# A change to a kernel

A Trainium2 kernel in Tile for eight cores. Each change is traced through the code before it is run; then its result is given, and at the end why.

## The inputs

From the reference program:

~~~python
kernel_name = 'mk_adj_preln_d2_adj_r2_9d2d4d'
~~~

The reference program's inputs, by name, type and shape, before any split over the cores:

~~~text
x: bfloat16 [8192, 128]
adj: bfloat16 [8192, 8192]
L0_gnn_W: bfloat16 [128, 128]
L0_gnn_b: bfloat16 [128]
L1_gnn_w_par: bfloat16 [256]
L1_gnn_b_par: bfloat16 [1]
L1_gnn_w_chi: bfloat16 [256]
L1_gnn_b_chi: bfloat16 [1]
~~~

## The kernel

This version passes the check below.

~~~python
import math
from contextlib import ExitStack
import concourse.bass as bass
from concourse import mybir
from concourse.masks import make_identity
BF = mybir.dt.bfloat16
F32 = mybir.dt.float32
I32 = mybir.dt.int32
AF = mybir.ActivationFunctionType
OP = mybir.AluOpType
ET = mybir.EngineType
GROUPS = [list(range(8))]
def input_shard_spec():
    return {}
def kernel(tc, ins, outs):
    nc = tc.nc
    adj, x = ins["adj"], ins["x"]
    out = outs[0]
    V, A, T_, G, S = nc.vector, nc.scalar, nc.tensor, nc.gpsimd, nc.sync
    with ExitStack() as top:
        ent = top.enter_context
        ent(tc.manual_schedule(engines={ET.PE, ET.Activation, ET.DVE, ET.SP}))
        cst = ent(tc.sbuf_pool(name="cst", bufs=1))
        bigp = ent(tc.sbuf_pool(name="big", bufs=1))
        dram = ent(tc.tile_pool(name="dram", bufs=1, space=bass.MemoryType.DRAM))
        pid = S.partition_id()
        AT = bigp.tile([128, 4, 32, 256], I32, name="AT")
        ATb = AT[:].bitcast(BF)
        t_dram = dram.tile([8, 128, 528], I32, name="t_dram")
        o_dram = dram.tile([8, 128, 1024], BF, name="o_dram")
        stA = ExitStack()
        natp = stA.enter_context(tc.sbuf_pool(name="nat", bufs=4))
        pa = stA.enter_context(tc.sbuf_pool(name="pa", bufs=1))
        accp = stA.enter_context(tc.psum_pool(name="acc0", bufs=1))
        psA = stA.enter_context(tc.psum_pool(name="psA", bufs=1))
        h_all = pa.tile([128, 8, 8, 128], BF, name="h_all")
        dis_all = [pa.tile([16, 128], F32, name=f"dis_all{m}") for m in range(4)]
        c = ent(
            tc.collective(
                replica_groups=GROUPS,
                shared_outs=[h_all[:]] + [d[:] for d in dis_all] + [t_dram[:], o_dram[:]],
                sems=7,
            )
        )
        nat = {}
        def load(n):
            k, pq = divmod(n, 4)
            T = nat[n] = natp.tile([128, 4096], BF, name="T")
            rows = adj[bass.ds(pid * 1024 + (pq * 256 + k * 64), 64), :]
            for p in range(4):
                S.dma_start(
                    out=T[32 * p : 32 * p + 32, :].rearrange("b (g c) -> b g c", c=256),
                    in_=rows.rearrange("(b h) (r p c) -> p b (h r) c", h=2, r=8, p=4)[p],
                )
        apid = A.partition_id()
        xb = cst.tile([128, 8, 128], BF, name="xb")
        xov = x[bass.ds(apid * 1024, 1024), :].rearrange("(p m a e) f -> p a m (e f)", p=4, m=4, a=32, e=2)
        for p in range(4):
            A.dma_start(out=xb[32 * p : 32 * p + 32].rearrange("a (m e) f -> a m (e f)", m=4), in_=xov[p])
        w_nat = cst.tile([128, 128], BF, name="w_nat")
        wsc = cst.tile([128, 4], BF, name="wsc")
        brow = cst.tile([1, 132], BF, name="brow")
        def load_weights():
            A.dma_start(out=w_nat[:], in_=ins["L0_gnn_W"][:, :])
            A.dma_start(out=wsc[:, 0:2], in_=ins["L1_gnn_w_par"][:].rearrange("(h f) -> f h", h=2))
            A.dma_start(out=wsc[:, 2:4], in_=ins["L1_gnn_w_chi"][:].rearrange("(h f) -> f h", h=2))
            A.dma_start(out=brow[:, 0:128], in_=ins["L0_gnn_b"][:].unsqueeze(0))
            A.dma_start(out=brow[:, 128:129], in_=ins["L1_gnn_b_par"][:].unsqueeze(0))
            A.dma_start(out=brow[:, 129:130], in_=ins["L1_gnn_b_chi"][:].unsqueeze(0))
        ident_f = cst.tile([128, 128], F32, name="ident_f")
        make_identity(nc, ident_f[:])
        ident_b = cst.tile([128, 128], BF, name="ident_b")
        V.tensor_copy(out=ident_b[:], in_=ident_f[:])
        sel = cst.tile([128, 32], F32, name="sel")
        V.reduce_sum(out=sel[:], in_=ident_f[:].rearrange("q (p b) -> q b p", p=4), axis=mybir.AxisListType.X)
        ones_row = cst.tile([1, 128], BF, name="ones_row")
        V.memset(ones_row[:], 1.0)
        ep5 = cst.tile([128, 1], F32, name="ep5")
        V.memset(ep5[:], 1e-5)
        x1 = cst.tile([128, 8, 128], F32, name="x1")
        wT = cst.tile([128, 128], BF, name="wT")
        bias_bc = cst.tile([128, 130], F32, name="bias_bc")
        dis_own = cst.tile([128, 8], F32, name="dis_own")
        hT = cst.tile([128, 1024], BF, name="hT")
        wrep = cst.tile([128, 2, 128], BF, name="wrep")
        t_src = cst.tile([128, 528], I32, name="t_src")
        t_own = t_src[:, 0:512].bitcast(BF).rearrange("q (t f) -> q t f", t=8)
        sr_own = t_src[:, 512:528].bitcast(F32).rearrange("q (t c) -> q t c", t=8)
        tT = cst.tile([128, 1024], BF, name="tT")
        h_own = pa.tile([128, 8, 128], BF, name="h_own")
        rs = pa.tile([128, 32], F32, name="rs")
        accs = [accp.tile([128, 512], F32, name=f"acc{h}") for h in range(2)]
        for h in range(2):
            V.memset(accs[h][:], 0.0)
        def trans(n):
            V.transpose(
                out=AT[:, n // 4, :, n % 4 * 64 : n % 4 * 64 + 64].rearrange("q m (b h) -> q h m b", h=2),
                in_=nat[n][:].bitcast(I32).rearrange("q (h m a) -> q h m a", h=2, a=32),
            )
        def rowsum(n, hh, on_dve):
            tin = nat[n][:, hh * 2048 : (hh + 1) * 2048]
            col = rs[:, 2 * n + hh : 2 * n + hh + 1]
            if on_dve:
                jv = natp.tile([128, 2048], BF, name="jv", bufs=1)
                V.tensor_scalar(out=jv[:], in0=tin, scalar1=1.0, scalar2=0.0, op0=OP.mult, op1=OP.add, accum_out=col)
            else:
                ja = natp.tile([128, 2048], BF, name="ja", bufs=1)
                A.activation(out=ja[:], in_=tin, func=AF.Copy, accum_out=col)
        def l0_mm(r, m, e, lo, hi):
            h = lo // 512
            rhs = ATb[:, :, r * 4 + m, :].rearrange("q k (i e) -> q k i e", e=2)
            if hi - lo <= 256:
                rhs = rhs[:, lo // 256, lo % 256 : lo % 256 + hi - lo, e]
            else:
                rhs = rhs[:, lo // 256 : hi // 256, :, e]
            T_.matmul(
                accs[h][:, lo - 512 * h : hi - 512 * h], lhsT=h_all[:, r, m * 2 + e, :], rhs=rhs,
                start=False, stop=False, skip_group_check=True,
            )
        prs, exs = {}, {}
        def chain_a(k, eng):
            pr = prs[k] = psA.tile([128, 2], F32, name="pr", tag="pr")
            for pq in range(4):
                T_.matmul(
                    pr[32 * pq : 32 * pq + 32, :], lhsT=sel[:], rhs=rs[:, k * 8 + pq * 2 : k * 8 + pq * 2 + 2],
                    start=True, stop=True, tile_position=(0, 32 * pq),
                )
            ex = exs[k] = pa.tile([128, 2], F32, name=f"ex{k}")
            eng.tensor_scalar_max(out=ex[:], in0=pr[:], scalar1=2.0**-63)
            A.activation(out=ex[:], in_=ex[:], func=AF.Ln)
            A.activation(out=ex[:], in_=ex[:], func=AF.Exp, scale=-0.5)
        def chain_b(k, eng):
            own = dis_own[:, 2 * k : 2 * k + 2]
            eng.scalar_tensor_tensor(out=own, in0=prs[k][:], scalar=0.0, in1=exs[k][:], op0=OP.is_gt, op1=OP.mult)
            pt2 = psA.tile([2, 128], F32, name="pt2", tag="pt2")
            T_.transpose(pt2[:], own, ident_f[:])
            drow = pa.tile([2, 128], F32, name=f"drow{k}")
            eng.tensor_copy(out=drow[:], in_=pt2[:])
            inc = c.remote_dma_broadcast_einops(
                dis_all[k][:], drow[:], remote_sem=c.sems[k], repeat="R p f -> S (R p) f"
            )
            c.wait_inc(c.sems[k], inc, acquire=[dis_all[k][:]])
        def chain_c(k):
            pd = psA.tile([128, 8, 2], F32, name="pd")
            T_.matmul(
                pd[:].rearrange("q r e -> q (r e)"), lhsT=dis_all[k][:], rhs=ident_f[0:16, 0:16], start=True, stop=True
            )
            dcol = pa.tile([128, 8, 2], F32, name="dcol", bufs=2)
            V.tensor_copy(out=dcol[:], in_=pd[:])
            for r in range(5):
                for e in range(2):
                    hv = h_all[:, r, k * 2 + e, :]
                    V.tensor_scalar_mul(out=hv, in0=hv, scalar1=dcol[:, r, e : e + 1])
            hv = h_all[:, 5:8, k * 2 : k * 2 + 2, :]
            G.tensor_tensor(
                out=hv, in0=hv, in1=dcol[:, 5:8, :].unsqueeze(3).to_broadcast([128, 3, 2, 128]), op=OP.mult
            )
        def xpart(k, lo, hi):
            for m in range(k):
                for r in range(8):
                    for e in range(2):
                        l0_mm(r, m, e, lo, hi)
        def ypart(k, rr=range(8)):
            top_ = (k + 1) * 256
            for h2 in range(k // 2 + 1):
                for r in rr:
                    for e in range(2):
                        l0_mm(r, k, e, h2 * 512, min(top_, h2 * 512 + 512))
        def ln_stats(src, pool, ts, mv, tag):
            st = pool.tile([128, len(ts), 6], F32, name=tag)
            for i, t in enumerate(ts):
                V.bn_stats(out=st[:, i, :], in_=src[:, t, :])
            for i, t in enumerate(ts):
                V.bn_aggr(out=mv[:, t, :], in_=st[:, i, :])
        def start_h():
            mv = pa.tile([128, 8, 2], F32, name="l0mv")
            ln_stats(xb, pa, range(8), mv, "l0st")
            rstd = pa.tile([128, 8], F32, name="l0rstd")
            A.activation(out=rstd[:], in_=mv[:, :, 1], func=AF.Ln, bias=ep5[:])
            A.activation(out=rstd[:], in_=rstd[:], func=AF.Exp, scale=-0.5)
            for t in range(8):
                V.tensor_scalar(
                    out=h_own[:, t, :], in0=xb[:, t, :], scalar1=mv[:, t, 0:1], scalar2=rstd[:, t : t + 1],
                    op0=OP.subtract, op1=OP.mult,
                )
            V.tensor_scalar_max(out=h_own[:], in0=h_own[:], scalar1=0.0)
            inc = c.remote_dma_broadcast_einops(
                h_all[:].rearrange("p r t f -> p r (t f)"), h_own[:].rearrange("p t f -> p (t f)"),
                remote_sem=c.sems[4], repeat="R p f -> S p R f",
            )
            c.wait_inc(c.sems[4], inc, acquire=[h_all[:]])
        def prep_weights():
            p0 = psA.tile([128, 128], BF, name="p0", tag="pr")
            T_.transpose(p0[:], w_nat[:], ident_b[:])
            V.tensor_copy(out=wT[:], in_=p0[:])
            p1 = psA.tile([128, 130], F32, name="p1", tag="pt2")
            T_.matmul(p1[:], lhsT=ones_row[:], rhs=brow[:, 0:130], start=True, stop=True)
            V.tensor_copy(out=bias_bc[:], in_=p1[:])
            for c2 in range(2):
                V.tensor_copy(out=wrep[:, c2, :], in_=wsc[:, 2 * c2 : 2 * c2 + 1].to_broadcast([128, 128]))
            for t in range(8):
                G.tensor_tensor(out=x1[:, t, :], in0=xb[:, t, :], in1=bias_bc[:, 0:128], op=OP.add)
        A.preload_act_table_set("natural_log_exp_and_others")
        start_h()
        for n in range(16):
            k, i = divmod(n, 4)
            load(n)
            if n == 15:
                rowsum(n, 0, False)
                rowsum(n, 1, True)
                trans(n)
            else:
                trans(n)
                rowsum(n, 0, False)
                rowsum(n, 1, n % 2 == 1)
            if n == 3:
                load_weights()
            if n == 6:
                prep_weights()
            if i == 3:
                chain_a(k, V)
                chain_b(k, V)
            if i == 0 and k > 0:
                xpart(k - 1, (k - 1) * 256, k * 256)
            if i == 1 and k > 0:
                chain_c(k - 1)
                if k < 3:
                    ypart(k - 1)
                else:
                    xpart(3, 768, 896)
                    ypart(2, range(0, 5))
        ypart(2, range(5, 8))
        xpart(3, 896, 1024)
        chain_c(3)
        ypart(3)
        A.copy(out=hT[:, 0:512], in_=accs[0][:])
        V.tensor_copy(out=hT[:, 512:1024], in_=accs[1][:])
        stA.close()
        with (
            tc.sbuf_pool(name="pb", bufs=1) as pb,
            tc.psum_pool(name="psB", bufs=1) as psB,
        ):
            pz = [psB.tile([128, 4, 128], F32, name=f"pz{h}") for h in range(2)]
            hTv = hT[:].rearrange("f (m q e) -> f m e q", m=4, e=2)
            mv = pb.tile([128, 8, 2], F32, name="l1mv")
            u = pb.tile([128, 8, 128], F32, name="u")
            sq = pb.tile([128, 8, 128], F32, name="sq")
            ss = pb.tile([128, 8], F32, name="ss")
            for h in range(2):
                ts = range(4 * h, 4 * h + 4)
                for t in ts:
                    T_.matmul(pz[h][:, t % 4, :], lhsT=hTv[:, t // 2, t % 2, :], rhs=wT[:], start=True, stop=True)
                for t in ts:
                    V.scalar_tensor_tensor(
                        out=x1[:, t, :], in0=pz[h][:, t % 4, :], scalar=dis_own[:, t : t + 1], in1=x1[:, t, :],
                        op0=OP.mult, op1=OP.add,
                    )
                ln_stats(x1, pb, ts, mv, f"l1st{h}")
                for t in ts:
                    V.tensor_scalar(
                        out=u[:, t, :], in0=x1[:, t, :], scalar1=mv[:, t, 0:1], scalar2=0.0,
                        op0=OP.subtract, op1=OP.max,
                    )
                    A.activation(out=sq[:, t, :], in_=u[:, t, :], func=AF.Square, accum_out=ss[:, t : t + 1])
            def small(name, n=8):
                return pb.tile([128, n], F32, name=name)
            lnv, lns, rstd, d, nrm, rn, xc, co = (
                small(s) for s in ("lnv", "lns", "rstd1", "dd", "nrm", "rn", "xc", "co")
            )
            u12, l12, d12 = (small(s, 16) for s in ("u12", "l12", "d12"))
            A.activation(out=lnv[:], in_=mv[:, :, 1], func=AF.Ln, bias=ep5[:])
            A.activation(out=rstd[:], in_=lnv[:], func=AF.Exp, scale=-0.5)
            V.tensor_scalar_max(out=ss[:], in0=ss[:], scalar1=2.0**-63)
            A.activation(out=lns[:], in_=ss[:], func=AF.Ln)
            V.tensor_tensor(out=d[:], in0=lns[:], in1=lnv[:], op=OP.subtract)
            V.tensor_scalar_max(out=d[:], in0=d[:], scalar1=2.0 * math.log(1e-15))
            A.activation(out=nrm[:], in_=d[:], func=AF.Exp, scale=0.5)
            A.activation(out=rn[:], in_=d[:], func=AF.Exp, scale=-0.5)
            V.tensor_scalar_min(out=xc[:], in0=nrm[:], scalar1=1.0 - 1e-7)
            V.tensor_scalar_add(out=u12[:, 0:8], in0=xc[:], scalar1=1.0)
            V.tensor_scalar(out=u12[:, 8:16], in0=xc[:], scalar1=-1.0, scalar2=1.0, op0=OP.mult, op1=OP.add)
            A.activation(out=l12[:], in_=u12[:], func=AF.Ln)
            A.preload_act_table_set("sigmoid_and_others")
            V.tensor_scalar(out=d12[:, 0:8], in0=u12[:, 0:8], scalar1=-1.0, scalar2=1e-30, op0=OP.add, op1=OP.max)
            V.tensor_scalar(out=d12[:, 8:16], in0=u12[:, 8:16], scalar1=-1.0, scalar2=-1e-30, op0=OP.add, op1=OP.min)
            V.reciprocal(out=d12[:], in_=d12[:])
            V.tensor_tensor(out=rn[:], in0=rn[:], in1=rstd[:], op=OP.mult)
            V.tensor_tensor(out=rn[:], in0=rn[:], in1=xc[:], op=OP.mult)
            V.tensor_tensor(out=l12[:], in0=l12[:], in1=d12[:], op=OP.mult)
            V.tensor_tensor(out=co[:], in0=l12[:, 0:8], in1=l12[:, 8:16], op=OP.add)
            V.tensor_scalar(out=co[:], in0=co[:], scalar1=0.5, scalar2=1.0, op0=OP.mult, op1=OP.max)
            V.tensor_tensor(out=co[:], in0=co[:], in1=rn[:], op=OP.mult)
            for t in range(8):
                V.tensor_scalar_mul(out=t_own[:, t, :], in0=u[:, t, :], scalar1=co[:, t : t + 1])
            pt = psB.tile([128, 1024], BF, name="pt")
            ptv = pt[:].rearrange("f (t q) -> f t q", t=8)
            for t in range(8):
                T_.transpose(ptv[:, t, :], t_own[:, t, :], ident_b[:])
            V.tensor_copy(out=tT[:, 0:512], in_=pt[:, 0:512])
            A.copy(out=tT[:, 512:1024], in_=pt[:, 512:1024])
            psr = psB.tile([128, 8, 2], F32, name="psr")
            for t in range(8):
                T_.matmul(psr[:, t, :], lhsT=tT[:, t * 128 : (t + 1) * 128], rhs=wsc[:, 1:4:2], start=True, stop=True)
            for c2 in range(2):
                V.tensor_scalar(
                    out=sr_own[:, :, c2], in0=psr[:, :, c2], scalar1=bias_bc[:, 128 + c2 : 129 + c2], scalar2=None,
                    op0=OP.add,
                )
        inc = c.remote_dma_broadcast_einops(t_dram[:], t_src[:], remote_sem=c.sems[5], repeat="R p f -> S R p f")
        c.wait_inc(c.sems[5], inc, acquire=[t_dram[:]])
        with (
            tc.sbuf_pool(name="pc", bufs=2) as pc,
            tc.psum_pool(name="psC", bufs=1) as psC,
        ):
            a_par = psC.tile([128, 1024], F32, name="a_par")
            a_chi = psC.tile([128, 1024], F32, name="a_chi")
            tpos = tT[:].rearrange("f (m e q) -> f m q e", m=4, e=2)
            trow = tT[:].rearrange("f (m e p a) -> f p m a e", m=4, e=2, p=4)
            for m in range(4):
                T_.matmul(
                    a_par[:, m * 256 : (m + 1) * 256], lhsT=wrep[:, 0, :], rhs=tpos[:, m], start=True, stop=True
                )
            for p in range(4):
                T_.matmul(
                    a_chi[:, p * 256 : (p + 1) * 256], lhsT=wrep[:, 1, :], rhs=trow[:, p], start=True, stop=True
                )
            sup = [psC.tile([128, 512], F32, name=f"sup{h}") for h in range(2)]
            pidv = V.partition_id()
            tls = {}
            def load_t(s):
                tl = tls[s] = pc.tile([128, 528], I32, name="tl", bufs=3)
                S.dma_start(out=tl[:], in_=t_dram[bass.ds((pid + s) % 8, 1)].squeeze(0))
            for s in range(8):
                rk = (pid + s) % 8
                if s == 0:
                    ts_, srs = t_own, sr_own
                else:
                    tl = tls[s]
                    ts_ = tl[:, 0:512].bitcast(BF).rearrange("q (t f) -> q t f", t=8)
                    srs = tl[:, 512:528].bitcast(F32).rearrange("q (t c) -> q t c", t=8)
                rv = ((pidv + s) % 8) * 4
                for m in range(4):
                    Bt = pc.tile([128, 2, 1024], BF, name="Bt", bufs=6)
                    bsrc = adj[bass.ds(rk * 1024, 1024), bass.ds(pid * 1024, 1024)].rearrange(
                        "(p m a e) c -> m p a e c", p=4, m=4, a=32, e=2
                    )[m]
                    for p in range(4):
                        S.dma_start(out=Bt[32 * p : 32 * p + 32], in_=bsrc[p])
                    if m == 3 and s < 7:
                        load_t(s + 1)
                    Sp = pc.tile([128, 1024, 2], BF, name="Sp", bufs=3)
                    Sc = pc.tile([128, 2, 1024], BF, name="Sc", bufs=3)
                    for e in range(2):
                        A.activation(out=Sp[:, :, e], in_=a_par[:], func=AF.Sigmoid, bias=srs[:, m * 2 + e, 0:1])
                    for e in range(2):
                        A.activation(out=Sc[:, e, :], in_=a_chi[:], func=AF.Sigmoid, bias=srs[:, m * 2 + e, 1:2])
                    spv = Sp[:].rearrange("q (k i) e -> q k (i e)", k=4)
                    V.tensor_tensor(
                        out=spv, in0=spv, in1=ATb[:, :, bass.ds(rv + m, 1), :].squeeze(2), op=OP.mult
                    )
                    V.tensor_tensor(out=Sc[:], in0=Sc[:], in1=Bt[:], op=OP.mult)
                    for e in range(2):
                        first = s == 0 and m == 0 and e == 0
                        last = s == 7 and m == 3 and e == 1
                        scv = Sc[:, e, :].rearrange("q (p k w) -> q k p w", p=4, k=4)
                        for h in range(2):
                            T_.matmul(
                                sup[h][:], lhsT=ts_[:, m * 2 + e, :], rhs=Sp[:, h * 512 : (h + 1) * 512, e],
                                start=first, stop=False,
                            )
                        for h in range(2):
                            T_.matmul(
                                sup[h][:], lhsT=ts_[:, m * 2 + e, :], rhs=scv[:, 2 * h : 2 * h + 2],
                                start=False, stop=last,
                            )
            supT = pc.tile([128, 1024], F32, name="supT", bufs=1)
            V.tensor_copy(out=supT[:, 0:512], in_=sup[0][:])
            A.copy(out=supT[:, 512:1024], in_=sup[1][:])
            pdp, psD = pc, psC
            pn = [psD.tile([128, 4, 128], F32, name=f"pn{h}") for h in range(2)]
            sv = supT[:].rearrange("f (m q e) -> f m e q", m=4, e=2)
            ssq = pdp.tile([128, 8], F32, name="ssq", bufs=1)
            sqj = pdp.tile([128, 128], F32, name="sqj", bufs=2)
            for t in range(8):
                T_.transpose(pn[t // 4][:, t % 4, :], sv[:, t // 2, t % 2, :], ident_f[:])
            for t in range(8):
                A.activation(
                    out=sqj[:], in_=pn[t // 4][:, t % 4, :], func=AF.Square, accum_out=ssq[:, t : t + 1]
                )
            nrm = pdp.tile([128, 8], F32, name="nrm2", bufs=1)
            th = pdp.tile([128, 8], F32, name="th2", bufs=1)
            A.activation(out=nrm[:], in_=ssq[:], func=AF.Sqrt)
            V.tensor_scalar_max(out=nrm[:], in0=nrm[:], scalar1=1e-15)
            A.activation(out=th[:], in_=nrm[:], func=AF.Tanh)
            V.reciprocal(out=nrm[:], in_=nrm[:])
            V.tensor_scalar_min(out=th[:], in0=th[:], scalar1=1.0 - 1e-5)
            V.tensor_tensor(out=th[:], in0=th[:], in1=nrm[:], op=OP.mult)
            ob = pdp.tile([128, 8, 128], BF, name="ob", bufs=1)
            for t in range(8):
                V.scalar_tensor_tensor(
                    out=ob[:, t, :], in0=pn[t // 4][:, t % 4, :], scalar=th[:, t : t + 1], in1=x1[:, t, :],
                    op0=OP.mult, op1=OP.add,
                )
            inc = c.remote_dma_broadcast_einops(
                o_dram[:], ob[:].rearrange("q t f -> q (t f)"), remote_sem=c.sems[6], repeat="R p f -> S R p f"
            )
            c.wait_inc(c.sems[6], inc, acquire=[o_dram[:]])
            ov = out[:, :].rearrange("(rp m a e) f -> m rp a (e f)", rp=32, m=4, a=32, e=2)
            iv = o_dram[:].rearrange("r (p a) (m g) -> m (r p) a g", p=4, m=4)
            for m in range(4):
                eng = S if m % 2 == 0 else A
                eng.dma_start(out=ov[m], in_=iv[m])
~~~

## The check

Each version is built for the chip and then run in the instruction-level simulator with its race detector on. The run must end, and the outputs must be finite and agree with the reference within bounds. A version can fail by a data race, a semaphore race, a deadlock, NaN or inf, wrong values, a read of memory that it has not written, or a refusal by the build. The simulator fills memory that was never written with NaN and refuses most reads of bytes that still belong to an earlier tile. Tile gives a tile its slot at its first write; tiles of one tag take their slots in the order in which the code first writes them, while other ready work may be reordered; a deadlock over slots is found when the kernel is built.

## Change 1, to the kernel above

~~~diff
--- before.py
+++ after.py
@@ -75,6 +75,8 @@
         V.reduce_sum(out=sel[:], in_=ident_f[:].rearrange("q (p b) -> q b p", p=4), axis=mybir.AxisListType.X)
         ones_row = cst.tile([1, 128], BF, name="ones_row")
         V.memset(ones_row[:], 1.0)
+        ones_b = cst.tile([128, 1], BF, name="ones_b")
+        V.memset(ones_b[:], 1.0)
         ep5 = cst.tile([128, 1], F32, name="ep5")
         V.memset(ep5[:], 1e-5)
         x1 = cst.tile([128, 8, 128], F32, name="x1")
@@ -118,11 +120,24 @@
                 start=False, stop=False, skip_group_check=True,
             )
         prs, exs = {}, {}
+        def pe_rowsum(k):
+            prs[k] = psA.tile([128, 2], F32, name="pr", tag="pr")
+            for rm in range(32):
+                col = ATb[:, k, rm, :].rearrange("q (w h e) -> q w h e", h=2, e=2)
+                for e in range(2):
+                    T_.matmul(
+                        prs[k][0:96, 1:2], lhsT=col[:, 0:96, 1, e], rhs=ones_b[:],
+                        start=(rm + e == 0), stop=(rm + e == 32),
+                    )
         def chain_a(k, eng):
-            pr = prs[k] = psA.tile([128, 2], F32, name="pr", tag="pr")
+            if k == 3:
+                prs[k] = psA.tile([128, 2], F32, name="pr", tag="pr")
+            pr = prs[k]
             for pq in range(4):
+                w = 1 if (k < 3 and pq < 3) else 2
                 T_.matmul(
-                    pr[32 * pq : 32 * pq + 32, :], lhsT=sel[:], rhs=rs[:, k * 8 + pq * 2 : k * 8 + pq * 2 + 2],
+                    pr[32 * pq : 32 * pq + 32, 0:w], lhsT=sel[:],
+                    rhs=rs[:, k * 8 + pq * 2 : k * 8 + pq * 2 + w],
                     start=True, stop=True, tile_position=(0, 32 * pq),
                 )
             ex = exs[k] = pa.tile([128, 2], F32, name=f"ex{k}")
@@ -147,13 +162,14 @@
             )
             dcol = pa.tile([128, 8, 2], F32, name="dcol", bufs=2)
             V.tensor_copy(out=dcol[:], in_=pd[:])
-            for r in range(5):
+            nv = 5 if k == 3 else 3
+            for r in range(nv):
                 for e in range(2):
                     hv = h_all[:, r, k * 2 + e, :]
                     V.tensor_scalar_mul(out=hv, in0=hv, scalar1=dcol[:, r, e : e + 1])
-            hv = h_all[:, 5:8, k * 2 : k * 2 + 2, :]
+            hv = h_all[:, nv:8, k * 2 : k * 2 + 2, :]
             G.tensor_tensor(
-                out=hv, in0=hv, in1=dcol[:, 5:8, :].unsqueeze(3).to_broadcast([128, 3, 2, 128]), op=OP.mult
+                out=hv, in0=hv, in1=dcol[:, nv:8, :].unsqueeze(3).to_broadcast([128, 8 - nv, 2, 128]), op=OP.mult
             )
         def xpart(k, lo, hi):
             for m in range(k):
@@ -190,7 +206,7 @@
             )
             c.wait_inc(c.sems[4], inc, acquire=[h_all[:]])
         def prep_weights():
-            p0 = psA.tile([128, 128], BF, name="p0", tag="pr")
+            p0 = psA.tile([128, 128], BF, name="p0")
             T_.transpose(p0[:], w_nat[:], ident_b[:])
             V.tensor_copy(out=wT[:], in_=p0[:])
             p1 = psA.tile([128, 130], F32, name="p1", tag="pt2")
@@ -212,7 +228,12 @@
             else:
                 trans(n)
                 rowsum(n, 0, False)
-                rowsum(n, 1, n % 2 == 1)
+                if i == 3:
+                    rowsum(n, 1, True)
+                elif k == 3:
+                    rowsum(n, 1, i == 2)
+                elif i == 2:
+                    pe_rowsum(k)
             if n == 3:
                 load_weights()
             if n == 6:
@@ -246,8 +267,12 @@
             u = pb.tile([128, 8, 128], F32, name="u")
             sq = pb.tile([128, 8, 128], F32, name="sq")
             ss = pb.tile([128, 8], F32, name="ss")
+            pt = psB.tile([128, 1024], BF, name="pt")
+            ptv = pt[:].rearrange("f (t q) -> f t q", t=8)
+            psr = psB.tile([128, 8, 2], F32, name="psr")
             for h in range(2):
                 ts = range(4 * h, 4 * h + 4)
+                hs = slice(4 * h, 4 * h + 4)
                 for t in ts:
                     T_.matmul(pz[h][:, t % 4, :], lhsT=hTv[:, t // 2, t % 2, :], rhs=wT[:], start=True, stop=True)
                 for t in ts:
@@ -262,50 +287,52 @@
                         op0=OP.subtract, op1=OP.max,
                     )
                     A.activation(out=sq[:, t, :], in_=u[:, t, :], func=AF.Square, accum_out=ss[:, t : t + 1])
-            def small(name, n=8):
-                return pb.tile([128, n], F32, name=name)
-            lnv, lns, rstd, d, nrm, rn, xc, co = (
-                small(s) for s in ("lnv", "lns", "rstd1", "dd", "nrm", "rn", "xc", "co")
-            )
-            u12, l12, d12 = (small(s, 16) for s in ("u12", "l12", "d12"))
-            A.activation(out=lnv[:], in_=mv[:, :, 1], func=AF.Ln, bias=ep5[:])
-            A.activation(out=rstd[:], in_=lnv[:], func=AF.Exp, scale=-0.5)
-            V.tensor_scalar_max(out=ss[:], in0=ss[:], scalar1=2.0**-63)
-            A.activation(out=lns[:], in_=ss[:], func=AF.Ln)
-            V.tensor_tensor(out=d[:], in0=lns[:], in1=lnv[:], op=OP.subtract)
-            V.tensor_scalar_max(out=d[:], in0=d[:], scalar1=2.0 * math.log(1e-15))
-            A.activation(out=nrm[:], in_=d[:], func=AF.Exp, scale=0.5)
-            A.activation(out=rn[:], in_=d[:], func=AF.Exp, scale=-0.5)
-            V.tensor_scalar_min(out=xc[:], in0=nrm[:], scalar1=1.0 - 1e-7)
-            V.tensor_scalar_add(out=u12[:, 0:8], in0=xc[:], scalar1=1.0)
-            V.tensor_scalar(out=u12[:, 8:16], in0=xc[:], scalar1=-1.0, scalar2=1.0, op0=OP.mult, op1=OP.add)
-            A.activation(out=l12[:], in_=u12[:], func=AF.Ln)
-            A.preload_act_table_set("sigmoid_and_others")
-            V.tensor_scalar(out=d12[:, 0:8], in0=u12[:, 0:8], scalar1=-1.0, scalar2=1e-30, op0=OP.add, op1=OP.max)
-            V.tensor_scalar(out=d12[:, 8:16], in0=u12[:, 8:16], scalar1=-1.0, scalar2=-1e-30, op0=OP.add, op1=OP.min)
-            V.reciprocal(out=d12[:], in_=d12[:])
-            V.tensor_tensor(out=rn[:], in0=rn[:], in1=rstd[:], op=OP.mult)
-            V.tensor_tensor(out=rn[:], in0=rn[:], in1=xc[:], op=OP.mult)
-            V.tensor_tensor(out=l12[:], in0=l12[:], in1=d12[:], op=OP.mult)
-            V.tensor_tensor(out=co[:], in0=l12[:, 0:8], in1=l12[:, 8:16], op=OP.add)
-            V.tensor_scalar(out=co[:], in0=co[:], scalar1=0.5, scalar2=1.0, op0=OP.mult, op1=OP.max)
-            V.tensor_tensor(out=co[:], in0=co[:], in1=rn[:], op=OP.mult)
-            for t in range(8):
-                V.tensor_scalar_mul(out=t_own[:, t, :], in0=u[:, t, :], scalar1=co[:, t : t + 1])
-            pt = psB.tile([128, 1024], BF, name="pt")
-            ptv = pt[:].rearrange("f (t q) -> f t q", t=8)
-            for t in range(8):
-                T_.transpose(ptv[:, t, :], t_own[:, t, :], ident_b[:])
-            V.tensor_copy(out=tT[:, 0:512], in_=pt[:, 0:512])
-            A.copy(out=tT[:, 512:1024], in_=pt[:, 512:1024])
-            psr = psB.tile([128, 8, 2], F32, name="psr")
-            for t in range(8):
-                T_.matmul(psr[:, t, :], lhsT=tT[:, t * 128 : (t + 1) * 128], rhs=wsc[:, 1:4:2], start=True, stop=True)
-            for c2 in range(2):
-                V.tensor_scalar(
-                    out=sr_own[:, :, c2], in0=psr[:, :, c2], scalar1=bias_bc[:, 128 + c2 : 129 + c2], scalar2=None,
-                    op0=OP.add,
-                )
+                def small(name, n=4):
+                    return pb.tile([128, n], F32, name=f"{name}{h}")
+                lnv, lns, rstd, d, nrm, rn, xc, co = (
+                    small(s) for s in ("lnv", "lns", "rstd", "dd", "nrm", "rn", "xc", "co")
+                )
+                u12, l12, d12 = (small(s, 8) for s in ("u12", "l12", "d12"))
+                A.activation(out=lnv[:], in_=mv[:, hs, 1], func=AF.Ln, bias=ep5[:])
+                A.activation(out=rstd[:], in_=lnv[:], func=AF.Exp, scale=-0.5)
+                V.tensor_scalar_max(out=ss[:, hs], in0=ss[:, hs], scalar1=2.0**-63)
+                A.activation(out=lns[:], in_=ss[:, hs], func=AF.Ln)
+                V.tensor_tensor(out=d[:], in0=lns[:], in1=lnv[:], op=OP.subtract)
+                V.tensor_scalar_max(out=d[:], in0=d[:], scalar1=2.0 * math.log(1e-15))
+                A.activation(out=nrm[:], in_=d[:], func=AF.Exp, scale=0.5)
+                A.activation(out=rn[:], in_=d[:], func=AF.Exp, scale=-0.5)
+                V.tensor_scalar_min(out=xc[:], in0=nrm[:], scalar1=1.0 - 1e-7)
+                V.tensor_scalar_add(out=u12[:, 0:4], in0=xc[:], scalar1=1.0)
+                V.tensor_scalar(out=u12[:, 4:8], in0=xc[:], scalar1=-1.0, scalar2=1.0, op0=OP.mult, op1=OP.add)
+                A.activation(out=l12[:], in_=u12[:], func=AF.Ln)
+                if h == 1:
+                    A.preload_act_table_set("sigmoid_and_others")
+                V.tensor_scalar(out=d12[:, 0:4], in0=u12[:, 0:4], scalar1=-1.0, scalar2=1e-30, op0=OP.add, op1=OP.max)
+                V.tensor_scalar(out=d12[:, 4:8], in0=u12[:, 4:8], scalar1=-1.0, scalar2=-1e-30, op0=OP.add, op1=OP.min)
+                V.reciprocal(out=d12[:], in_=d12[:])
+                V.tensor_tensor(out=rn[:], in0=rn[:], in1=rstd[:], op=OP.mult)
+                V.tensor_tensor(out=rn[:], in0=rn[:], in1=xc[:], op=OP.mult)
+                V.tensor_tensor(out=l12[:], in0=l12[:], in1=d12[:], op=OP.mult)
+                V.tensor_tensor(out=co[:], in0=l12[:, 0:4], in1=l12[:, 4:8], op=OP.add)
+                V.tensor_scalar(out=co[:], in0=co[:], scalar1=0.5, scalar2=1.0, op0=OP.mult, op1=OP.max)
+                V.tensor_tensor(out=co[:], in0=co[:], in1=rn[:], op=OP.mult)
+                for t in ts:
+                    if h == 1 and t % 2 == 0:
+                        A.activation(out=t_own[:, t, :], in_=u[:, t, :], func=AF.Copy, scale=co[:, t % 4 : t % 4 + 1])
+                    else:
+                        V.tensor_scalar_mul(out=t_own[:, t, :], in0=u[:, t, :], scalar1=co[:, t % 4 : t % 4 + 1])
+                for t in ts:
+                    T_.transpose(ptv[:, t, :], t_own[:, t, :], ident_b[:])
+                V.tensor_copy(out=tT[:, h * 512 : h * 512 + 512], in_=pt[:, h * 512 : h * 512 + 512])
+                for t in ts:
+                    T_.matmul(
+                        psr[:, t, :], lhsT=tT[:, t * 128 : (t + 1) * 128], rhs=wsc[:, 1:4:2], start=True, stop=True
+                    )
+                for c2 in range(2):
+                    V.tensor_scalar(
+                        out=sr_own[:, hs, c2], in0=psr[:, hs, c2], scalar1=bias_bc[:, 128 + c2 : 129 + c2],
+                        scalar2=None, op0=OP.add,
+                    )
         inc = c.remote_dma_broadcast_einops(t_dram[:], t_src[:], remote_sem=c.sems[5], repeat="R p f -> S R p f")
         c.wait_inc(c.sems[5], inc, acquire=[t_dram[:]])
         with (
~~~

### Trace

1. The diff, hunk by hunk.
 - New tile `ones_b` [128,1] BF in `cst`, filled by a V memset.
 - New `pe_rowsum(k)`: it allocates `prs[k]` (tag `pr`) and issues 64 matmuls into `[0:96, 1:2]`. `chain_a` allocates `pr` only for k=3, and its matmuls write w=1 or 2 columns.
 - `chain_c`: the V/Pool split moves to `nv` = 3, or 5 for k=3.
 - `p0` leaves tag `pr` for its own tag.
 - Main loop: the second-half `rowsum` is kept for i=3 and for k=3; `pe_rowsum` runs at i=2 when k<3.
 - Phase B: `pt` and `psr` are allocated before the loop, and the coefficient chain runs per half h with [128,4] tiles. Half of h=1's `t_own` goes to ScalarE, and the `tT` copy is all on V.

2. Does phase A still fit? SBUF bytes per partition, rounded to 32: `cst` 15456 + 32 for `ones_b` = 15488; `AT` 131072; `nat` 4·8192 + 2·4096 = 40960; `pa` 16384+2048+2048+128+128+2048+128+64+192+32 = 23200. Phase C adds 62752 to 146560, giving 209312, which also fits. PSUM in phase A: two `acc` banks plus `pr`, `pt2`, `pd`, `p0` make 6 of 8. Phase B holds `pz0`, `pz1`, `pt` (1024·2 B = one bank) and `psr`: 4 banks.

3. Does `pe_rowsum` add the right elements? `trans(n)` stores at `AT[:, k, m, i*64 + 2b + h]`; as BF the index is `i*128 + 4b + 2h + e`. With "(w h e)", w = 32i + b. So `col[:, 0:96, 1, e]` is half h=1 of pieces i=0,1,2. The 32×32 block transpose puts column a on partition 32p+a and row b on the free axis. Summing over 128 partitions, 32 `rm` and 2 `e` therefore covers r, p, c of row b. The old path put the sum over p of `rs[32p+b, 2n+1]` at partition 32·pq+b, column 1; with pq=i that is the same place.

4. Flags: first trip rm=0, e=0 has start true. Trip rm=0, e=1 gives 1, so start is false. A middle trip, rm=16, has both false. The last, rm=31, e=1, gives 32 and stop; rm=31, e=0 gives 31. There is one start and one stop. Both operands are BF in SBUF, the stationary one is 128×96, the output fp32 in one bank: legal for TensorE. `ones_b` is memset by V before use.

5. Has all of AT for `pe_rowsum(0)` been written? At n=2 `trans(2)` is issued just before, after n=0 and n=1; the columns read stop at w=95, and piece 3 starts at w=96. Tile gives PE the wait on V. n=6 and n=10 repeat this with k=1,2.

6. Does the later `start=True` in `chain_a` destroy column 1? At k=0, pq=0 it writes `pr[0:32, 0:1]` with start. The Trainium skill's PSUM page states that the first-matmul flag clears written bits over the bank and quadrants but not data, and unwritten bytes stay readable. Nothing accumulates into column 1 afterwards, and PE writes land in issue order. The sums survive.

7. Are all of `pr[:]` and the read `rs` columns written? pq=0..2: column 0 by w=1, column 1 partitions 0..95 by `pe_rowsum`. pq=3: w=2 writes both, from `rs` columns 8k+6 and 8k+7; `rowsum(n, 1, True)` supplies the latter at i=3. Odd columns 1, 3, 5 are never filled for k<3 and never read. For k=3, n=12,13 go to ScalarE, 14 to V, 15 has its own branch, and w=2 throughout. No hole.

8. Could tag `pr` deadlock? First writes come at n=2, 6, 10 and then n=15. `prs[0]` is last read by `chain_b(0)` on V at n=3, before any V work that n=6 needs. At n=6 `prep_weights` follows while `prs[1]` is live: with the old tag, `p0` would have waited on a tile not yet released by n=7; the new tag `p0` avoids that. `p1` on `pt2` falls between `chain_b(0)` and `chain_b(1)`, both copied out by V. No cycle appears.

9. `chain_c`: k<3 gives V r=0..2 and Pool r=3..7 with broadcast shape [128,5,2,128]; k=3 gives 5 and 3. Every r is scaled once, all in SBUF, and the matmuls that read `h_all` are ordered by Tile's tracking.

10. Phase B, h=0: `ln_stats` fills `mv[:, 0:4]`, Square fills `ss[:, 0:4]`; only `hs` is read. `u12` holds 0:4 and 4:8, `l12` likewise, `co` is indexed by t%4. h=1 uses t=4..7 and names ending in 1, so no tile is shared. No unwritten column of `mv` or `ss` is read.

11. Can PE writing `pt` for h=1 meet V reading `pt` for h=0 in one bank? Transpose t=4 needs `t_own[:, 4]`, written by ScalarE from `co`, which V computes after its copy of `pt[:, 0:512]`. V is strict FIFO, and Tile also tracks same-bank pairs of two engines. `psr` behaves alike: its h=1 matmuls need the h=1 `tT` copy, behind V's h=0 reads of `psr`. Bits cleared by h=1 leave h=0 data alone, which is already evacuated.

12. ScalarE: all Ln and Exp for both halves precede `preload_act_table_set("sigmoid_and_others")`, now only at h==1. The following Copy is in every set, and a [128,1] pointer scale is a normal ACTIVATE operand. `u` and `co` are written earlier by V. The broadcast of `t_src` must follow ScalarE's writes too; the transposes read those same slices, and Tile tracks writers through the view.

13. PE order in phase B is pz0, transposes, `psr`, then pz1; h=0 on V needs nothing of h=1, so no engine waits on later work.

14. Nothing traced fails. The riskiest new access is V's read of `pr` column 1 after the four start matmuls; it is closed by `start=True` clearing bits rather than data, with `stop=(rm + e == 32)` already passed. What is left is a small doubt over builder checks on the 96-wide group and the Copy with a pointer scale. The forecast is a pass.

Verdict before the run: it passes the check (chance of passing: 86 in 100).

### Result

The version passed the check.

## Why change 1 passed

A near version deadlocked:

~~~text
concourse.bass_interp.DeadlockException: Deadlock detected!
Tile p0_437 (needed by I-438, InstMatmult from kernel.py::210) is waiting for a slot of tag 'pr' of pool 'psA' (bufs=1); all of that tag's slots are held by pr_372.
Tile T_610 (needed by I-611, InstDMACopy from kernel.py::51) is waiting for a slot of tag 'T' (without tag= or offset=, a tile's tag is its name) of pool 'nat' (bufs=4); all of that tag's slots are held by T_453, T_478, T_502, T_537.
If the tiles on a line above must be live at the same time, raise bufs= for their tag or give some of them another tag.
[cut]
~~~

From that version to this one:

~~~diff
--- before.py
+++ after.py
@@ -207,5 +207,5 @@
             c.wait_inc(c.sems[4], inc, acquire=[h_all[:]])
         def prep_weights():
-            p0 = psA.tile([128, 128], BF, name="p0", tag="pr")
+            p0 = psA.tile([128, 128], BF, name="p0")
             T_.transpose(p0[:], w_nat[:], ident_b[:])
             V.tensor_copy(out=wT[:], in_=p0[:])
~~~

The place most exposed was tag `pr`, which has one slot because `psA` has `bufs=1`. The change makes `pe_rowsum(1)` write `prs[1]` at n=6, one trip earlier than the old `chain_a`, and its last reader is `chain_b(1)` at n=7. `prep_weights` runs between them, also at n=6. What keeps it right is `p0 = psA.tile([128, 128], BF, name="p0")`, which now has its own tag and bank (6 of 8 in phase A).

The near version differs only in `tag="pr"` on that line. Its message says `p0_437` waits for the slot held by `pr_372`, by the code order `prs[1]`. The transpose into `p0` then holds up PE, whose `chain_a(1)` matmuls come behind it. V waits at the copy into `wT`, ahead of `chain_b(1)`, whose read would free the slot. The wait on `T_610` is likely downstream, since the stalled V would free no `nat` slots.

In the kernel before the change `p0` shared `pr` safely, because `chain_a` allocated at i=3: at n=6 the only earlier tile, `prs[0]`, had been read at n=3. The rule comes from the code and the message: with one slot, the next tile must not be first written ahead of the old tile's last reader when that reader is held, on in-order engines, behind that write.

The trace in hindsight. The trace reached the outcome by the right cause: step 8 decided it, putting `prs[1]` live at n=6 and saying "the new tag `p0` avoids that". Recounted, the totals 210720 and 209312, the single start and stop over 64 matmuls, the piece-to-partition map and the `nv` split agree with the code. One clause is too wide: step 10's "no tile is shared" holds for the tiles of `small` and for `l1st0` and `l1st1`, while `mv`, `ss`, `u`, `sq`, `pt` and `psr` serve both halves in disjoint slices, which does no harm. The pass settles step 14's doubt over builder checks on the 96-wide group and the Copy with a pointer scale, for build and simulator only; behaviour on a chip is not run. Step 6 rested on the Trainium skill's rule that the first-matmul flag clears bits and not data, and the simulated values agree with it.

To carry over. When a change makes a PSUM tile live from an earlier loop trip, list every other tile sharing its single-slot tag that is first written between its new first write and its last read.
